# A change to a kernel

A Trainium2 kernel in raw Bass. Each change is traced through the code before it is run; then its result is given, and at the end why.

## The inputs

The reference program's inputs, by name, type and shape:

~~~text
L0_attn_x: float32 [2, 512, 256]
L0_attn_in_proj_w: float32 [10272, 256]
L0_attn_conv_w: float32 [6144, 1, 4]
L0_attn_conv_b: float32 [6144]
L0_attn_dt_bias: float32 [32]
L0_attn_A_log: float32 [32]
L0_attn_D: float32 [32]
L0_attn_norm_w: float32 [4096]
L0_attn_out_proj_w: float32 [256, 4096]
L0_ffn_expert_bias: float32 [8]
L0_ffn_gate_w: float32 [8, 256]
L0_ffn_w1: float32 [8, 128, 256]
L0_ffn_w2: float32 [8, 256, 128]
L0_ffn_w3: float32 [8, 128, 256]
L0_ffn_sw1: float32 [128, 256]
L0_ffn_sw2: float32 [256, 128]
L0_ffn_sw3: float32 [128, 256]
L0_c: float32 [2, 256]
L0_wmod: float32 [256, 1536]
L1_attn_Wq: float32 [128, 256]
L1_attn_Wk: float32 [128, 256]
L1_attn_Wv: float32 [256, 256]
L1_attn_Wo: float32 [256, 256]
L1_ffn_w_shared1: float32 [256, 176]
L1_ffn_w_shared2: float32 [176, 256]
L1_ffn_w1: float32 [8, 256, 176]
L1_ffn_w2: float32 [8, 176, 256]
L1_ffn_w_router: float32 [256, 8]
L1_c: float32 [2, 256]
L1_wmod: float32 [256, 1536]
~~~

## The kernel

This version passes the check below. Parts that the changes do not touch are left out, as marked.

~~~python
from contextlib import ExitStack
import concourse.bass as bass
from concourse import mybir
B, S, D = 2, 512, 256
T = B * S
P = 128
KT = D // P
NT = T // P
TB = S // P
H = 32
G = 8
NG = 8
HG = H // NG
LN_EPS = 1e-5
RMS_EPS = 1e-6
E = 8
E1 = E + 1
HID1 = 176
FT = (E1, -(-E1 * HID1 // P))
K = 32
QG = 4
NQ = P // QG
OC = 4 * QG * 5
QB32 = 32
N = B * H
FIRST = 4
ORDER = [HG * k + m for k in list(range(0, NG, 2)) + list(range(1, NG, 2)) for m in range(HG)]
NEG = -3.0e38
CST = 3 * P + H + E * E + QG + 2 * K
C_STACK = 3 * P
C_LOWER = C_STACK + H
C_BLOCK = C_LOWER + E * E
C_IOTA = C_BLOCK + QG
CH = 8
PIECES = 3
def build_block(nc, io, stop=None):
    fp32, bf16, i32 = mybir.dt.float32, mybir.dt.bfloat16, mybir.dt.int32
    ALU = mybir.AluOpType
    ACT = mybir.ActivationFunctionType
    ctx = ExitStack()
    with ctx:
        def sb(name, shape, dt=fp32):
            return ctx.enter_context(nc.sbuf_tensor(name, shape, dt))
        def sem(name):
            return ctx.enter_context(nc.semaphore(name))
        bank = [ctx.enter_context(nc.psum_tensor(f"bank{n}", [P, 512], fp32)) for n in range(8)]
# ... lines 47 to 63 left out
        rstd = sb("rstd", [P, NT])
        nwt = sb("nwt", [P, 3, NT])
        router = sb("router", [P, 2, KT, E])
        later = ExitStack()
        resident_sb = sb
        scan = ctx.enter_context(ExitStack())
        def sb(name, shape, dt=fp32):
            return scan.enter_context(nc.sbuf_tensor(name, shape, dt))
        dtv = sb("dtv", [P, NT, H])
        cs = sb("cs", [P, NT, H])
        dec = sb("dec", [P, NT, H])
        etot = sb("etot", [P, NT, H])
        csb = sb("csb", [P, 2, S])
        csd = nc.dram_tensor("csd", (B, H, S), fp32, kind="Internal").ap()
        wbs = sb("wbs", [P, 2, G, 512], bf16)
        CB = sb("CB", [P, G, TB, P])
        Btok = sb("Btok", [P, G, TB, P])
        CT = sb("CT", [P, G, S])
        BT = sb("BT", [P, S])
        ug = sb("ug", [P, 2, S])
        wA = sb("wA", [P, 4, 512])
        wAh = wA[:, :, :].bitcast(bf16).rearrange("p a (n c) -> p a n c", c=2)[:, :, :, 1]
        wAl = sb("wAl", [P, 2, 512], bf16)
        wB = sb("wB", [P, 2, HG, D])
        chn = sb("chn", [P, H, CH])
        u = sb("u", [P, 2, S])
        thx = sb("thx", [P, 2, S])
        thg = sb("thg", [P, S])
        gs = sb("gs", [P, 4, S])
        rel = sb("rel", [P, S])
        scb = gs[:, 0:2, :].rearrange("p a (b n) -> p (a b) n", n=P)
        Em = sb("Em", [P, 2, S - P])
        Mm = sb("Mm", [P, 2, S])
        dtmp = Mm[:, :, :].rearrange("p a (b t h) -> p (a b) t h", t=NT, h=H)
        csq = dtmp[:, 0].rearrange("p t h -> p (t h)")
        csr = dtmp[:, 1].rearrange("p t h -> p (t h)")
        xbuf = sb("xbuf", [P, 2 * S + 6 * (S - P)])
        Xdt = xbuf[:, 0:2 * S].rearrange("p (a n) -> p a n", a=2)
        Xw, CE, St = (xbuf[:, 2 * S + 2 * m * (S - P):2 * S + 2 * (m + 1) * (S - P)].rearrange("p (a n) -> p a n", a=2)
                      for m in range(3))
        yv = sb("yv", [P, 2, S])
        def ub(gq, m):
            return (yv if gq < FIRST and gq % 2 else ug)[:, m, :]
        yb = sb("yb", [P, 8, S])
        ysq = sb("ysq", [P, S])
        sqa = sb("sqa", [P, 2, S])
        ssv = sb("ssv", [P, TB])
        rg = sb("rg", [P, TB])
        wm = yb[:, :, :].rearrange("p a b -> p (a b)")[:, 0:KT * 6 * D].rearrange(
            "p (k n) -> p k n", k=KT)
        wm1 = Btok[:, :, :, :].rearrange("p a b c -> p (a b c)")[:, 0:KT * 6 * D].rearrange(
            "p (k n) -> p k n", k=KT)
        wbf = CB[:, :, :, :].rearrange("p a b c -> p a (b c)")
        scb_sign = gs[:, 0:2, :].rearrange("p a b -> p (a b)")
        scan.close()
        def sb(name, shape, dt=fp32):
            return later.enter_context(nc.sbuf_tensor(name, shape, dt))
        sel = sb("sel", [PIECES * E1, sum(FT) * P], bf16)
        F1 = max(FT)
        w13 = sb("w13", [P, F1, 512])
        w13s = sb("w13s", [P, 2, F1, 512], bf16)
        w2 = sb("w2", [P, F1, D])
        w2s = sb("w2s", [P, 2, F1, D], bf16)
        selw = w2[0:PIECES * E1, :, :].rearrange("p f d -> p (f d)")[:, 0:sum(FT) * P]
        pr = sb("pr", [P, NT, E])
        prb = sb("prb", [P, NT, E])
        rank = sb("rank", [P, NT, E])
        cmpa = sb("cmpa", [P, NT, E, E])
        cmpb = sb("cmpb", [P, NT, E, E])
        comb = sb("comb", [P, NT, E1])
        cpt = sb("cpt", [P, NT, E1])
        cpb = sb("cpb", [P, NT, PIECES, E1], bf16)
        cbT = sb("cbT", [PIECES * E1, T], bf16)
        r1 = sb("r1", [P, NT])
        sS = sb("sS", [P, 2, S])
        ua = sb("ua", [P, 2, S])
        uc = sb("uc", [P, 2, S])
        fth = sb("fth", [P, 2, S])
        fg = sb("fg", [P, S])
        hf = sb("hf", [P, 3, S])
        hfh = hf[:, :, :].bitcast(bf16).rearrange("p f (n c) -> p f n c", c=2)[:, :, :, 1]
        hfl = sb("hfl", [P, 3, S], bf16)
        xo = sb("xo", [P, TB, D])
        zerob = sb("zerob", [P, P + S], bf16)
        later.close()
        def sb(name, shape, dt=fp32):
            return ctx.enter_context(nc.sbuf_tensor(name, shape, dt))
# ... lines 151 to 167 left out
        PV = sb("PV", [P, TB, PIECES, P, 4], bf16)
# ... lines 169 to 172 left out
        OH = sb("OH", [P, TB, 2, NQ, P], bf16)
# ... lines 174 to 176 left out
        VW = sb("VW", [P, 2, 4 * (OC + QG * 5)])
# ... lines 178 to 189 left out
        names = ("d_cst d_x d_c d_wm0 d_wm1 d_small d_wbc d_out "
# ... lines 191 to 193 left out
                 "bcp_done wbs_hi wbs_done idb_done "
                 "c_proj c_raw c_step c_th c_bc c_mm c_evac c_cbm d_chn "
                 "wsplit wo_done px raw_done tr_x xdt_done pg thg_done gs_done e_done rel_done L_done "
                 "M_done c0_done cv_step thx_done xT_done xw_done ce_done ps rc_step py yc_done "
                 "yb_done ysq_done sq_add ssq_done out_done rg_step oa_done "
                 "x1_done "
# ... lines 200 to 209 left out
        QB, VB = (0, 1, 3, 4), (2, 5)
        GB = (0, 4)
        block = ctx.enter_context(nc.Block())
        NWT = 11
        ROOT = 12
        def rsqrt_steps(dve, out, v, tmp, step, first):
            n = first
            nc.vector.tensor_scalar(tmp[0].bitcast(i32), v.bitcast(i32), 1, None,
                                    ALU.logical_shift_right).then_inc(step, 1)
            dve.wait_ge(step, n + 1)
            nc.vector.tensor_scalar(out.bitcast(i32), tmp[0].bitcast(i32), -1.0, float(0x5f3759df),
                                    ALU.mult, ALU.add).then_inc(step, 1)
            n = 2
# ... lines 223 to 233 left out
        def head(n):
            return (n, n // H, ORDER[n % H]) if 0 <= n < N else None
        def out_tile(s):
            m = s - 6
            return (m % TB, m // TB) if 0 <= m < N else None
        def former(gq):
            b, g = gq // G, gq % G
            return H * (b - 1) + ORDER.index(H - G + g) + 1 if b else 0
        @block.sync
        def _(sp):
# ... lines 244 to 254 left out
            def load_slot(s):
                if h0 := head(s):
                    n, b, hid = h0
                    if n > 1:
                        sp.wait_ge(q["rel_done"], n - 1)
                    sp.dma_start(csb[:, n % 2, :], csd[b, hid].partition_broadcast(P)).then_inc(d_cb[n % 2], 16)
                    if n > 3:
                        sp.wait_ge(q["pg"], n - 3)
                    sp.dma_start(wA[:, n % 4, :], io["win"][hid]).then_inc(d_wA[n % 4], 16)
                if s % HG == HG - 1 and (h3 := head(s - 3)):
                    n, b, hid = h3
                    k = n // HG
                    if k > 1:
                        sp.wait_ge(q["out_done"], TB * (k - 1))
                    sp.dma_start(wB[:, k % 2], io["wob"][hid:hid + HG].rearrange("h p d -> p h d")).then_inc(d_wB[k % 2], 16)
            sp.wait_ge(q["csr_done"], 1)
            for b in range(B):
# ... lines 272 to 275 left out
            def experts_load(L):
                n = FT[L]
                if L == 0:
                    sp.wait_ge(q["x1_done"], 1)
                else:
                    sp.wait_ge(q["a_x"], B)
                sp.dma_start(selw, io["sel"]).then_inc(q["d_sel"], 16)
                sp.dma_start(w13[:, 0:n, 0:io[f"w13_{L}"].shape[2]], io[f"w13_{L}"]).then_inc(q["d_w13"], 16)
                sp.wait_ge(q["sel_done"], L + 1)
                sp.dma_start(w2[:, 0:n, :], io[f"w2_{L}"]).then_inc(q["d_w2"], 16)
            def store():
                sp.dma_start(io["out"].rearrange("(t p) d -> p t d", p=P), x_sb[:]).then_inc(q["d_out"], 16)
                sp.wait_ge(q["d_out"], 16)
# ... lines 289 to 310 left out
        def _(pe):
            def modulation(L):
                w = (wm, wm1)[L]
                pe.wait_ge(q[f"d_wm{L}"], 16)
                for n, m in enumerate((0, 1, 3, 4)):
                    for ft in range(KT):
                        o = (n * KT + ft) * B
                        for kt in range(KT):
                            last = nc.tensor.matmul(
                                bank[4][:, o:o + B], w[:, kt, m * D + ft * P:m * D + (ft + 1) * P],
                                sc[:, (L * KT + kt) * B:(L * KT + kt + 1) * B],
                                start=kt == 0, stop=kt == KT - 1)
                last.then_inc(q["modp_done"], 1)
            def gates():
                for L in range(2):
                    w = (wm, wm1)[L]
                    for n, m in enumerate((2, 5)):
                        for b in range(B):
                            o = (L * 2 + n) * B + b
                            for kt in range(KT):
                                last = nc.tensor.matmul(
                                    bank[o // 2][:, (o % 2) * D:(o % 2 + 1) * D],
                                    scb[:, (L * KT + kt) * B + b, :], w[:, kt, m * D:(m + 1) * D],
                                    start=kt == 0, stop=kt == KT - 1)
                last.then_inc(q["gmod_done"], 1)
            pe.wait_ge(q["sc_done"], 1)
            modulation(0)
            def transposed_rows(n):
                for b in range(B):
                    pe.wait_ge(q["xh_done"], n * B + b + 1)
                    for ft in range(KT):
                        for t in range(TB):
                            last = nc.tensor.transpose(
                                bank[b * KT + ft][:, t * P:(t + 1) * P],
                                acc[:, b * TB + t, ft * P:(ft + 1) * P], ident)
                        last.then_inc(q["tr_done"], 1)
# ... lines 347 to 367 left out
            def split_product(out, wpart, hpart):
                n = 0
                for a, c in ((0, 0), (0, 1), (1, 0)):
                    for kt in range(KT):
                        last = nc.tensor.matmul(out, wpart(a, kt), hpart(c, kt), start=n == 0, stop=n == 5)
                        n += 1
                return last
            def group_half(gq, m, out):
                b, g = gq // G, gq % G
                return split_product(
                    out, lambda a, kt: wbs[:, a, g, (m * KT + kt) * P:(m * KT + kt + 1) * P],
                    lambda a, kt: hTs[:, a, kt, b * S:(b + 1) * S])
            def turn_keys(out):
                for t in range(TB):
                    last = nc.tensor.transpose(out[:, t * P:(t + 1) * P], BT[:, t * P:(t + 1) * P], ident)
                last.then_inc(q["c_mm"], 1)
            def meet(gq, out):
                for t in range(TB):
                    last = nc.tensor.matmul(out[:, t * P:(t + 1) * P], BT[:, t * P:(t + 1) * P],
                                            CT[:, gq % G, t * P:(t + 1) * P], start=True, stop=True)
                last.then_inc(q["c_mm"], 1)
            def first_rows(gq):
                if gq == 1:
                    pe.wait_ge(q["mods_done"], 2)
                if gq > 1:
                    pe.wait_ge(q["c_step"], 6 * gq - 6)
                for m in range(2):
                    group_half(gq, m, bank[GB[gq % 2] + m][:, :]).then_inc(q["c_proj"], 1)
            def first_products(gq):
                pe.wait_ge(q["c_bc"], 2 * gq + 2)
                if gq:
                    pe.wait_ge(q["c_evac"], 2 * gq)
                turn_keys(bank[3])
                meet(gq, bank[2])
            def group_slot(s):
# ... lines 403 to 405 left out
                if r == 0:
                    pe.wait_ge(q["c_evac"], 2 * gq)
                    if s == 0:
                        pe.wait_ge(q["csr_done"], 1)
# ... lines 410 to 417 left out
                if r == 3:
                    pe.wait_ge(q["c_evac"], 2 * gq + 1)
                    pe.wait_ge(q["c_bc"], 2 * gq + 2)
                    meet(gq, bank[7])
            def scan_slot(s):
                h0, h1, h2, e = head(s), head(s - 1), head(s - 2), out_tile(s)
                if h0:
# ... lines 425 to 427 left out
                    if n == 0:
                        pe.wait_ge(q["c_step"], 6 * (FIRST - 1))
                    else:
                        pe.wait_ge(q["cv_step"], 3 * n)
# ... lines 432 to 442 left out
                if h1:
# ... lines 444 to 447 left out
                    else:
                        pe.wait_ge(q["c_evac"], 2 * FIRST)
                    for t in range(TB):
                        last = nc.tensor.transpose(bank[2][:, t * P:(t + 1) * P],
# ... lines 452 to 462 left out
                if e:
                    t, k = e
                    if t == 0:
                        pe.wait_ge(q["wo_done"], HG * (k + 1))
                        pe.wait_ge(q["yb_done"], HG * (k + 1))
                    if TB * k + t:
                        pe.wait_ge(q["oa_done"], TB * k + t)
# ... lines 470 to 473 left out
                if h1:
                    n = h1[0]
                    pe.wait_ge(q["xdt_done"], n + 1)
                    pe.wait_ge(q["M_done"], n + 1)
                    if n:
                        pe.wait_ge(q["yc_done"], n)
                    else:
                        pe.wait_ge(q["c_step"], 6 * FIRST)
                    for c in range(TB):
                        nc.tensor.matmul(bank[5][:, c * P:(c + 1) * P], Xdt[:, n % 2, c * P:(c + 1) * P],
# ... lines 484 to 525 left out
                def number(f, b):
                    return (FT[0] * B if L else 0) + nf * b + f
                def products(m):
                    f, b, par = m % nf, m // nf, m % 2
                    n = number(f, b)
                    if n > 1:
                        pe.wait_ge(q["fa_done"], n - 1)
                    pe.wait_ge(q["fw_done"], (FT[0] if L else 0) + f + 1)
                    for m in range(w13n):
                        split_product(bank[3 * par + m][:, :],
                                      lambda a, kt: w13s[:, a, f, (m * KT + kt) * P:(m * KT + kt + 1) * P],
                                      lambda a, kt: hTs[:, a, kt, b * S:(b + 1) * S])
                def select(m):
                    f, b = m % nf, m // nf
                    o = (FT[0] * P if L else 0) + f * P
                    nc.tensor.matmul(bank[3 * (m % 2) + 2][:, :], sel[:, o:o + P],
                                     cbT[:, b * S:(b + 1) * S], start=True, stop=True).then_inc(q["fu"], 1)
                def rows_out(m):
                    f, b = m % nf, m // nf
                    pe.wait_ge(q["w2_done"], (FT[0] if L else 0) + f + 1)
                    pe.wait_ge(q["fhs_done"], number(f, b) + 1)
                    for t in range(TB):
                        for a, c in ((0, 0), (0, 1), (1, 0)):
                            last = nc.tensor.matmul(bank[6 + t // 2][:, (t % 2) * D:(t % 2 + 1) * D],
                                                    (hfh, hfl)[a][:, m % 3, t * P:(t + 1) * P], w2s[:, c, f, :],
                                                    start=False, stop=False, skip_group_check=True)
                    last.then_inc(q["fout"], 1)
# ... lines 553 to 616 left out
                    def spread(i, n):
                        c = NQ * b + 4 * n + i
                        if c > 3:
                            pe.wait_ge(q["a_arg"], c - 3)
                        nc.tensor.matmul(
                            bank[QB[i]][:, :], selQ[:, 4 * (n % 2) + i, :, :].rearrange("p k h -> p (k h)"),
                            qst[:, n // 2, b, :], start=True, stop=True).then_inc(q["a_Q"], 1)
                    def weigh(i, n, par):
                        c = NQ * b + 4 * n + i
                        if i == 0:
                            m = NQ // 4 * b + n
                            pe.wait_ge(q["a_vwt"], m + 1)
                            if not (type(m) is int and m < 2):
                                pe.wait_ge(q["a_oc"], m - 1)
                        pe.wait_ge(q["a_E"], c + 1)
                        nc.tensor.matmul(bank[VB[par]][0:OC, :], VW[:, par, i * OC:(i + 1) * OC], Ex[:, i, :],
                                         start=i == 0, stop=i == 3).then_inc(q["a_PV"], 1)
                    def turn(n, par):
                        m = NQ // 4 * b + n
                        if not (type(m) is int and m == 0):
                            pe.wait_ge(q["a_O5"], m)
                        pe.wait_ge(q["a_oc"], m + 1)
                        for t in range(TB):
                            last = nc.tensor.transpose(bank[6][:, t * OC:(t + 1) * OC],
                                                       oc[:, par, t * P:(t + 1) * P], ident[0:OC, 0:OC])
                        last.then_inc(q["a_oT"], 1)
                    def attend(n, par):
                        for i in range(4):
                            spread(i, n)
                            if i == 3:
                                weigh(0, n, par)
                            elif type(n) is not int or n:
                                weigh(i + 1, n - 1, 1 - par)
                            if i == 0 and (type(n) is not int or n > 1):
                                turn(n - 2, par)
# ... lines 652 to 703 left out
        def _(act):
            act.wait_ge(q["d_c"], 16)
            nc.scalar.activation(sc[:], cT[:], ACT.Tanh, scale=0.5).then_inc(q["thc_done"], 1)
            def modulate(n, L):
                act.wait_ge(q["mods_done"], L + 1)
                for b in range(B):
                    for ft in range(KT):
                        act.wait_ge(q["tr_done"], 4 * n + b * KT + ft + 1)
                        nc.scalar.activation(hT[:, ft, b * S:(b + 1) * S], bank[b * KT + ft][:, :], ACT.Identity,
                                             bias=mods[:, L, 2 * (n % 2), ft, b:b + 1],
                                             scale=mods[:, L, 2 * (n % 2) + 1, ft, b:b + 1]).then_inc(q["hT_done"], 1)
            modulate(0, 0)
            act.wait_ge(q["d_wbc"], 16)
            nc.scalar.activation(wbs[:, 0], wbf, ACT.Copy).then_inc(q["wbs_hi"], 1)
            act.wait_ge(q["dtz_done"], 2)
            nc.scalar.activation(dtmp[:, 1], dtmp[:, 1], ACT.Exp).then_inc(q["act_seq"], 1)
            act.wait_ge(q["act_seq"], 1)
            nc.scalar.activation(dtmp[:, 1], dtmp[:, 1], ACT.Ln, bias=1.0).then_inc(q["act_seq"], 1)
            nc.scalar.activation(small[:, H:2 * H], small[:, H:2 * H], ACT.Exp).then_inc(q["act_seq"], 1)
            act.wait_ge(q["dex_done"], 1)
            nc.scalar.activation(dec[:], dec[:], ACT.Exp).then_inc(q["e_dt"], 1)
            nc.scalar.activation(etot[:], etot[:], ACT.Exp).then_inc(q["e_dt"], 1)
            def group_taps(gq, m, pa):
                last = nc.scalar.activation(ub(gq, m), pa, ACT.Identity, scale=bcp[:, gq % G, m, 3:4],
                                            bias=bcp[:, gq % G, m, 4:5])
                last.then_inc(q["c_raw"], 1)
            def group_tanh(gq, m):
                if gq:
                    act.wait_ge(q["c_bc"], 2 * gq - 1 + m)
                nc.scalar.activation(thx[:, m, :], ub(gq, m), ACT.Tanh).then_inc(q["c_th"], 1)
            def keep_keys(gq, pa):
                act.wait_ge(q["c_mm"], 2 * gq + 1)
                if former(gq):
                    act.wait_ge(q["ps"], former(gq))
                nc.scalar.activation(Btok[:, gq % G, :, :].rearrange("p t n -> p (t n)"), pa, ACT.Copy)\
                    .then_inc(q["c_evac"], 1)
            def keep_meet(gq, pa):
                act.wait_ge(q["c_mm"], 2 * gq + 2)
                if former(gq):
                    act.wait_ge(q["M_done"], former(gq))
                nc.scalar.activation(CB[:, gq % G, :, :].rearrange("p t n -> p (t n)"), pa, ACT.Copy)\
                    .then_inc(q["c_evac"], 1)
            def first_rows(gq):
                if gq > 1:
                    act.wait_ge(q["c_bc"], 2 * gq - 2)
                act.wait_ge(q["c_proj"], 2 * gq + 2)
                for m in range(2):
                    group_taps(gq, m, bank[GB[gq % 2] + m][:, :])
            def first_tanh(gq):
                act.wait_ge(q["c_step"], 6 * gq + 6)
                for m in range(2):
                    group_tanh(gq, m)
            def first_evac(gq):
                keep_keys(gq, bank[3][:, :])
                keep_meet(gq, bank[2][:, :])
            def group_slot(s):
                gq, r = FIRST + s // 4, s % 4
                if gq >= B * G:
                    return
# ... lines 763 to 774 left out
                    group_tanh(gq, 1)
                    keep_keys(gq, bank[7][:, :])
                if r == 3:
                    keep_meet(gq, bank[7][:, :])
            def scan_slot(s):
                h0, h1, h2 = head(s), head(s - 1), head(s - 2)
                def since(name, n):
                    if n > 0:
                        act.wait_ge(q[name], n)
                if h1:
                    n = h1[0]
                    since("gs_done", n)
                    act.wait_ge(q["pg"], n + 1)
                    nc.scalar.activation(thg[:], bank[1][:, :], ACT.Tanh, scale=0.5).then_inc(q["thg_done"], 1)
                if h0:
                    n, b, hid = h0
                    since("xT_done", n - 1)
                    act.wait_ge(q["px"], n + 1)
                    nc.scalar.activation(u[:, n % 2, :], bank[0][:, :], ACT.Identity, scale=chn[:, hid, 3:4],
                                         bias=chn[:, hid, 4:5]).then_inc(q["raw_done"], 1)
                if h1:
                    n, b, hid = h1
                    since("py", n - 1)
                    since("xw_done", n - 1)
                    act.wait_ge(q["tr_x"], n + 1)
                    for t in range(TB):
                        last = nc.scalar.activation(Xdt[:, n % 2, t * P:(t + 1) * P], bank[2][:, t * P:(t + 1) * P],
                                                    ACT.Copy, scale=dtv[:, b * TB + t, hid:hid + 1])
                    last.then_inc(q["xdt_done"], 1)
                if h0:
                    n, b, hid = h0
                    since("ce_done", n - 1)
                    act.wait_ge(d_cb[n % 2], 16 * (n // 2 + 1))
                    nc.scalar.activation(Em[:, n % 2, :], csb[:, n % 2, P:S], ACT.Exp).then_inc(q["e_done"], 1)
                    since("L_done", n)
                    for t in range(TB):
                        last = nc.scalar.activation(rel[:, t * P:(t + 1) * P], csb[:, n % 2, t * P:(t + 1) * P], ACT.Relu,
                                                    scale=-1.0, bias=cs[:, b * TB + t, hid:hid + 1])
                    last.then_inc(q["rel_done"], 1)
                if h2:
                    n = h2[0]
                    k, m = n // HG, n % HG
                    since(*(("sq_add", 3 * k + m - 1) if m else ("ssq_done", k - 1)))
                    act.wait_ge(q["yb_done"], n + 1)
                    nc.scalar.activation(ysq[:] if m else sqa[:, k % 2, :], yb[:, n % 8, :], ACT.Square)\
                        .then_inc(q["ysq_done"], 1)
                if h0:
                    n = h0[0]
                    if n:
                        act.wait_ge(q["M_done"], n)
                    else:
                        act.wait_ge(q["c_evac"], 2 * FIRST)
                    act.wait_ge(q["rel_done"], n + 1)
                    nc.scalar.activation(bank[3][:, :], rel[:], ACT.Exp, scale=-1.0).then_inc(q["L_done"], 1)
                    since("xT_done", n)
                    if h1:
                        act.wait_ge(q["xdt_done"], h1[0] + 1)
                    act.wait_ge(q["cv_step"], 3 * n + 3)
                    nc.scalar.activation(bank[2][:, :], u[:, n % 2, :], ACT.Tanh, scale=0.5).then_inc(q["thx_done"], 1)
                group_slot(s)
            act.wait_ge(q["bcp_done"], 1)
            act.wait_ge(q["d_chn"], 16)
            first_rows(0)
            first_rows(1)
            first_tanh(0)
            for gq in range(1, FIRST):
                if gq + 1 < FIRST:
                    first_rows(gq + 1)
                first_tanh(gq)
                first_evac(gq - 1)
            first_evac(FIRST - 1)
            for s in range(N + 2):
                scan_slot(s)
            if stop == 0:
                return
            def experts(L):
                n0, nf = 2 * L + 1, FT[L]
                w = 512 if L == 0 else 256
                base = FT[0] * B if L else 0
                modulate(n0, L)
                act.wait_ge(q["d_w13"], 16 * (L + 1))
                if L:
                    act.wait_ge(q["a_x"], B)
                def high_half(f):
                    nc.scalar.activation(w13s[:, 0, f, 0:w], w13[:, f, 0:w], ACT.Copy).then_inc(q["fw_hi"], 1)
                for f in range(2 if L == 0 else nf):
                    high_half(f)
                if L == 0:
                    act.wait_ge(q["rt_p"], 1)
                    nc.scalar.activation(pr[:].rearrange("p t e -> p (t e)"), bank[6][:, 0:NT * E], ACT.Tanh,
                                         scale=0.5).then_inc(q["rt_act"], 1)
                    for f in range(2, nf):
                        high_half(f)
                else:
                    act.wait_ge(q["rt_dve"], 1)
                    nc.scalar.activation(pr[:], pr[:], ACT.Exp).then_inc(q["rt_act"], 1)
                act.wait_ge(q["d_w2"], 16 * (L + 1))
                for f in range(nf):
                    nc.scalar.activation(w2s[:, 0, f, :], w2[:, f, :], ACT.Copy).then_inc(q["w2_hi"], 1)
                def hidden(m):
                    n, par = base + m, m % 2
                    def since(name, m):
                        if m > 0:
                            act.wait_ge(q[name], m)
                    since("fh_done", n - 1)
                    act.wait_ge(q["fu"], n + 1)
                    if L == 0:
                        nc.scalar.activation(sS[:, par, :], bank[3 * par + 2][:, :], ACT.Copy).then_inc(q["fs_c"], 1)
                        act.wait_ge(q["fa_done"], n + 1)
                        nc.scalar.activation(fth[:, par, :], ua[:, par, :], ACT.Tanh, scale=0.5)\
                            .then_inc(q["fth_done"], 1)
                    else:
                        nc.scalar.activation(fth[:, par, :], bank[3 * par][:, :], ACT.Tanh, scale=0.5)\
                            .then_inc(q["fth_done"], 1)
                for m in range(B * nf):
# ... lines 890 to 893 left out
            def heads():
# ... lines 895 to 937 left out
                def turned(b):
                    act.wait_ge(q["a_attT"], b + 1)
                    for kt in range(KT):
                        last = nc.scalar.activation(attT[:, kt, :], bank[kt][:, :], ACT.Copy)
                    last.then_inc(q["a_attc"], 1)
                pieces(0, lambda: None)
                for b in range(B):
                    def part(i, n):
                        c = NQ * b + 4 * n + i
                        if not (type(c) is int and c < 4):
                            act.wait_ge(q["a_arg"], c - 3)
                        act.wait_ge(q["a_Q"], c + 1)
                        nc.scalar.activation(tb_[:, i, :], bank[QB[i]][:, :], ACT.Identity,
                                             scale=scl[:, bass.ds(4 * n + i, 1), 1:2].squeeze(1)).then_inc(q["a_tb"], 1)
                    def grow(i, n):
                        c = NQ * b + 4 * n + i
                        if not (type(c) is int and c < 4):
                            act.wait_ge(q["a_PV"], c - 3)
                        act.wait_ge(q["a_arg"], c + 1)
                        nc.scalar.activation(Ex[:, i, :], arg[:, i, :], ACT.Exp).then_inc(q["a_E"], 1)
                    def keep(n, par):
                        m = NQ // 4 * b + n
                        if not (type(m) is int and m < 2):
                            act.wait_ge(q["a_oT"], m - 1)
                        act.wait_ge(q["a_PV"], 4 * m + 4)
                        nc.scalar.activation(oc[:, par, :], bank[VB[par]][0:OC, :], ACT.Copy).then_inc(q["a_oc"], 1)
                    def attend(n, par):
                        for i in range(4):
                            part(i, n)
                            if i > 1 or type(n) is not int or n:
                                grow((i - 2) % 4, n if i > 1 else n - 1)
                        if type(n) is not int or n:
                            keep(n - 1, 1 - par)
# ... lines 971 to 991 left out
        def _(dve):
            count = [0]
            def link(ins):
                count[0] += 1
                ins.then_inc(q["dve_seq"], 1)
                dve.wait_ge(q["dve_seq"], count[0])
            dve.wait_ge(q["thc_done"], 1)
            link(nc.vector.scalar_tensor_tensor(out=sc[:], in0=sc[:], scalar=1.0, in1=cT[:], op0=ALU.add, op1=ALU.mult))
            nc.vector.tensor_scalar(sc[:], sc[:], 0.5, None, ALU.mult).then_inc(q["sc_done"], 1)
            dve.wait_ge(q["sc_done"], 1)
            nc.vector.tensor_copy(scb, sc[:].unsqueeze(2).to_broadcast([P, 2 * KT * B, P])).then_inc(q["scb_done"], 1)
            dve.wait_ge(q["d_cst"], 16)
            nc.vector.tensor_copy(identb[:], ident).then_inc(q["idb_done"], 1)
            def row_stats(b0, b1):
                for t in range(b0 * TB, b1 * TB):
                    last = nc.vector.bn_stats(stats[:, t, :], x_sb[:, t, :])
                link(last)
                for t in range(b0 * TB, b1 * TB):
                    last = nc.vector.bn_aggr(mv[:, t, :], stats[:, t, :])
                link(last)
                part = slice(b0 * TB, b1 * TB)
                link(nc.vector.tensor_scalar(nwt[:, 2, part], mv[:, part, 1], LN_EPS, None, ALU.add))
            def row_roots(b0, b1):
                part = slice(b0 * TB, b1 * TB)
                rsqrt_steps(dve, rstd[:, part], nwt[:, 2, part], (nwt[:, 0, part], nwt[:, 1, part]), q["dve_seq"],
                            count[0])
                count[0] += NWT
            def normal_rows(b0, b1):
                for b in range(b0, b1):
                    for t in range(b * TB, (b + 1) * TB):
                        last = nc.vector.tensor_scalar(acc[:, t, :], x_sb[:, t, :], mv[:, t, 0:1], rstd[:, t:t + 1],
                                                       ALU.subtract, ALU.mult)
                    last.then_inc(q["xh_done"], 1)
            def normalise(b0, b1):
                row_stats(b0, b1)
                row_roots(b0, b1)
                normal_rows(b0, b1)
            def split_rows(n):
                for b in range(B):
                    for ft in range(KT):
                        dve.wait_ge(q["hT_done"], 4 * n + b * KT + ft + 1)
                        part = slice(b * S, (b + 1) * S)
                        link(nc.vector.tensor_copy(hTs[:, 0, ft, part], hT[:, ft, part]))
                        nc.vector.tensor_tensor(hTs[:, 1, ft, part], hT[:, ft, part], hTs[:, 0, ft, part],
                                                ALU.subtract).then_inc(q["hts_done"], 1)
            def take_modulation(L):
                dve.wait_ge(q["modp_done"], L + 1)
                link(nc.vector.tensor_copy(mods[:, L].rearrange("p b c d -> p (b c d)"), bank[4][:, 0:16]))
                for m in (1, 3):
                    last = nc.vector.tensor_scalar(mods[:, L, m], mods[:, L, m], 1.0, None, ALU.add)
                last.then_inc(q["mods_done"], 1)
# ... lines 1043 to 1066 left out
            def clamp_gates(L):
                dve.wait_ge(q["gm_done"], 4)
                gv = gm[:, L].rearrange("p b c d -> p (b c d)")
                sg = (scb_sign, ex_sign)[L]
                link(nc.vector.tensor_scalar(sg, gv, 0.0, 2.0, ALU.is_ge, ALU.mult))
                link(nc.vector.scalar_tensor_tensor(out=gv, in0=gv, scalar=-1.0, in1=gv, op0=ALU.mult, op1=ALU.max))
                link(nc.vector.tensor_scalar(gv, gv, 0.25, None, ALU.max))
                link(nc.vector.scalar_tensor_tensor(out=gv, in0=sg, scalar=-1.0, in1=gv, op0=ALU.add, op1=ALU.mult))
            dve.wait_ge(q["dcs_done"], 1)
# ... lines 1076 to 1085 left out
            def group_tap(gq, m, d, pa):
                o = ub(gq, m)[:, d:S]
                nc.vector.scalar_tensor_tensor(out=o, in0=pa[:, 0:S - d], scalar=bcp[:, gq % G, m, 3 - d:4 - d],
                                               in1=o, op0=ALU.mult, op1=ALU.add).then_inc(q["c_step"], 1)
            def keys(gq):
                if gq:
                    dve.wait_ge(q["c_mm"], 2 * gq)
                dve.wait_ge(q["c_th"], 2 * gq + 1)
                nc.vector.scalar_tensor_tensor(out=BT[:], in0=thx[:, 0, :], scalar=1.0, in1=ub(gq, 0),
                                               op0=ALU.add, op1=ALU.mult).then_inc(q["c_bc"], 1)
            def queries(gq):
                if former(gq):
                    dve.wait_ge(q["ce_done"], former(gq))
                dve.wait_ge(q["c_th"], 2 * gq + 2)
                nc.vector.scalar_tensor_tensor(out=CT[:, gq % G, :], in0=thx[:, 1, :], scalar=1.0,
                                               in1=ub(gq, 1), op0=ALU.add, op1=ALU.mult)\
                    .then_inc(q["c_bc"], 1)
            def first_group(gq):
                dve.wait_ge(q["c_raw"], 2 * gq + 2)
                for d in (1, 2, 3):
                    for m in range(2):
                        if d > 1:
                            dve.wait_ge(q["c_step"], 6 * gq + 2 * (d - 2) + m + 1)
                        group_tap(gq, m, d, bank[GB[gq % 2] + m])
                dve.wait_ge(q["c_step"], 6 * gq + 6)
                keys(gq)
                queries(gq)
            def group_slot(s):
                gq, r = FIRST + s // 4, s % 4
                if gq >= B * G or r == 3:
                    return
# ... lines 1117 to 1126 left out
            def scan_slot(s):
                h0, h1, h2, e = head(s), head(s - 1), head(s - 2), out_tile(s)
                def since(name, n):
                    if n > 0:
                        dve.wait_ge(q[name], n)
                def root(*steps):
                    if e and e[0] == 0:
                        for k in steps:
                            root_step(k, e[1])
                if h1:
                    n, b, hid = h1
                    since("py", n - 1)
                    dve.wait_ge(q["L_done"], n + 1)
                    if n % H % (H // 2) < HG:
                        dve.wait_ge(q["c_cbm"], G * b + hid % G + 1)
                    nc.vector.tensor_tensor(Mm[:, n % 2, :], CB[:, hid % G, :, :].rearrange("p t n -> p (t n)"),
                                            bank[3][:, :], ALU.mult).then_inc(q["M_done"], 1)
                    since("yb_done", n - 3)
                    dve.wait_ge(q["thg_done"], n + 1)
# ... lines 1146 to 1148 left out
                def tap(d):
                    if h0:
                        n, b, hid = h0
                        dve.wait_ge(q["cv_step"], 3 * n + d - 1) if d > 1 else dve.wait_ge(q["raw_done"], n + 1)
                        nc.vector.scalar_tensor_tensor(out=u[:, n % 2, d:S], in0=bank[0][:, 0:S - d],
                                                       scalar=chn[:, hid, 3 - d:4 - d],
                                                       in1=u[:, n % 2, d:S],
                                                       op0=ALU.mult, op1=ALU.add).then_inc(q["cv_step"], 1)
# ... lines 1157 to 1175 left out
                    dve.wait_ge(q["py"], n + 1)
                    nc.vector.scalar_tensor_tensor(out=yv[:, n % 2, :], in0=xT[:, n % 4, :],
                                                   scalar=chn[:, hid, 5:6], in1=bank[5][:, :],
                                                   op0=ALU.mult, op1=ALU.add).then_inc(q["yc_done"], 1)
                root(2)
                tap(1)
                root(3)
                tap(2)
                root(4)
                tap(3)
                state(0)
                root(5)
                state(1)
                root(6)
                state(2)
                root(7, 8)
                if h0:
                    n = h0[0]
                    since("yc_done", n - 3)
                    dve.wait_ge(q["thx_done"], n + 1)
                    dve.wait_ge(q["cv_step"], 3 * n + 3)
                    nc.vector.scalar_tensor_tensor(out=xT[:, n % 4, :], in0=bank[2][:, :], scalar=1.0, in1=u[:, n % 2, :],
                                                   op0=ALU.add, op1=ALU.mult).then_inc(q["xT_done"], 1)
                root(9, 10, 11)
                if e:
                    t, k = e
                    if t == 0:
                        dve.wait_ge(q["rg_step"], ROOT * (k + 1))
                    if TB * k + t:
                        dve.wait_ge(q["oa_done"], TB * k + t)
                    dve.wait_ge(q["out_done"], TB * k + t + 1)
                    row = k // NG * TB + t
                    nc.vector.scalar_tensor_tensor(out=acc[:, row, :], in0=bank[6][:, 0:D], scalar=rg[:, t:t + 1],
                                                   in1=acc[:, row, :], op0=ALU.mult, op1=ALU.add).then_inc(q["oa_done"], 1)
                group_slot(s)
            def root_step(k, ng):
                step, base = q["rg_step"], ROOT * ng
                if ng or k:
                    dve.wait_ge(step, base + k)
                t0, t1 = nwt[:, 0, 0:TB], nwt[:, 1, 0:TB]
                if k == 0:
                    dve.wait_ge(q["ssq_done"], ng + 1)
                    ins = nc.vector.tensor_scalar(ssv[:], bank[4][:, S - P:S - P + TB], 1.0 / (HG * P), 16 * RMS_EPS,
                                                  ALU.mult, ALU.add)
                elif k == 1:
                    ins = nc.vector.tensor_scalar(t0.bitcast(i32), ssv[:].bitcast(i32), 1, None,
                                                  ALU.logical_shift_right)
                elif k == 2:
                    if ng:
                        dve.wait_ge(q["oa_done"], TB * ng)
                    ins = nc.vector.tensor_scalar(rg[:].bitcast(i32), t0.bitcast(i32), -1.0, float(0x5f3759df),
                                                  ALU.mult, ALU.add)
                elif k % 3 == 0:
                    ins = nc.vector.tensor_tensor(t0, rg[:], rg[:], ALU.mult)
                elif k % 3 == 1:
                    ins = nc.vector.scalar_tensor_tensor(out=t1, in0=t0, scalar=-0.5, in1=ssv[:], op0=ALU.mult,
                                                         op1=ALU.mult)
                else:
                    ins = nc.vector.scalar_tensor_tensor(out=rg[:], in0=t1, scalar=1.5, in1=rg[:], op0=ALU.add,
                                                         op1=ALU.mult)
                ins.then_inc(step, 1)
            dve.wait_ge(q["e_dt"], 2)
            dve.wait_ge(q["bcp_done"], 1)
            for gq in range(FIRST):
                first_group(gq)
            clamp_gates(0)
            for s in range(N + 6):
                scan_slot(s)
            dve.wait_ge(q["oa_done"], TB * NG * B)
            for b in range(B):
                part = slice(b * TB, (b + 1) * TB)
                link(nc.vector.tensor_tensor(acc[:, part, :], acc[:, part, :],
                                             gm[:, 0, 0, b, :].unsqueeze(1).to_broadcast([P, TB, D]), ALU.mult))
            nc.vector.tensor_tensor(x_sb[:], x_sb[:], acc[:], ALU.add).then_inc(q["x1_done"], 1)
            dve.wait_ge(q["x1_done"], 1)
            if stop == 0:
                return
            def experts(L):
                n0, nf = 2 * L + 1, FT[L]
                base = FT[0] * B if L else 0
                normalise(L, B)
                dve.wait_ge(q["d_sel"], 16 * (L + 1))
                nc.vector.tensor_copy(sel[:], selw).then_inc(q["sel_done"], 1)
                nc.vector.memset(zerob[:], 0.0).then_inc(q["zb_done"], 1)
                split_rows(n0)
                if L == 0:
                    dve.wait_ge(q["rt_act"], 1)
                    link(nc.vector.tensor_scalar(pr[:], pr[:], 0.5, 0.5, ALU.mult, ALU.add))
                    link(nc.vector.tensor_tensor(prb[:], pr[:],
                                                 small[:, 2 * H:2 * H + E].unsqueeze(1).to_broadcast([P, NT, E]), ALU.add))
                    crit = prb
                else:
                    dve.wait_ge(q["rt_p"], 2)
                    z = bank[6][:, 0:NT * E].rearrange("p (t e) -> p t e", t=NT)
                    link(nc.vector.tensor_reduce(r1[:], z, mybir.AxisListType.X, ALU.max))
# ... lines 1271 to 1303 left out
                    def since(name, m):
                        if type(m) is not int or m > 0:
                            dve.wait_ge(q[name], m)
# ... lines 1307 to 1333 left out
                def add_experts(b):
                    dve.wait_ge(q["fout"], base + nf * (b + 1))
                    for m in range(2):
                        last = nc.vector.tensor_tensor(xo[:, 2 * m:2 * m + 2, :],
                                                       bank[6 + m][:, :].rearrange("p (t d) -> p t d", t=2),
                                                       gm[:, L, 1, b, :].unsqueeze(1).to_broadcast([P, 2, D]), ALU.mult)
                    link(last)
                    part = slice(b * TB, (b + 1) * TB)
                    nc.vector.tensor_tensor(x_sb[:, part, :], x_sb[:, part, :], xo[:], ALU.add).then_inc(q["xf_done"], 1)
                    dve.wait_ge(q["xf_done"], L * B + b + 1)
# ... lines 1344 to 1351 left out
            def heads():
# ... lines 1353 to 1365 left out
                TK = 4 + 2 * (K // 8)
                def choice_starts(b):
                    dve.wait_ge(q["a_qkc"], 2 * b + 1)
                    if b:
                        dve.wait_ge(q["a_code"], b)
                    nc.vector.tensor_copy(wk[:, 0, 0, ::-1], ks[:, b, :]).then_inc(tk[0], 1)
                    nc.vector.tensor_scalar(wk[:, 1, 0, :], ks[:, b, :], -1.0, None, ALU.mult).then_inc(tk[1], 1)
                def extremes(b):
                    for side in range(2):
                        dve.wait_ge(tk[side], TK * b + 1)
                        if b:
                            dve.wait_ge(q["a_ext"], 2 * b)
                        nc.vector.max(e8[:, side, :], wk[:, side, 0, :]).then_inc(q["a_e8"], 1)
                    for side in range(2):
                        dve.wait_ge(q["a_e8"], 2 * b + side + 1)
                        nc.vector.tensor_scalar(ext[:, b, side:side + 1], e8[:, side, 0:1],
                                                2.0 * side - 1.0, None, ALU.mult).then_inc(q["a_ext"], 1)
                def next_eight(b, r, par):
                    for side in range(2):
                        dve.wait_ge(tk[side], TK * b + 2 * r + 1)
                        nc.vector.max(m8[:, side, par, :], wk[:, side, par, :]).then_inc(tk[side], 1)
                def strike_eight(b, r, par):
                    for side in range(2):
                        dve.wait_ge(tk[side], TK * b + 2 * r + 2)
                        nc.vector.match_replace(wk[:, side, 1 - par, :], m8[:, side, par, :],
                                                wk[:, side, par, :], NEG).then_inc(tk[side], 1)
                def choice_ends(b, part):
                    done = TK * b + 1 + 2 * (K // 8)
                    for side in range(2):
# ... lines 1395 to 1400 left out
                        else:
                            ins = nc.vector.scalar_tensor_tensor(out=code[:, side, :], in0=rk[:, side, :],
                                                                 scalar=float(side * K), in1=hit[:, side, :],
                                                                 op0=ALU.add, op1=ALU.mult)
                        ins.then_inc(tk[side], 1)
                    if part == 2:
                        for side in range(2):
# ... lines 1408 to 1412 left out
                def add_heads(b):
                    dve.wait_ge(q["a_out"], b + 1)
                    for m in range(2):
                        last = nc.vector.tensor_tensor(xo1[:, 2 * m:2 * m + 2, :],
                                                       bank[m][:, :].rearrange("p (t d) -> p t d", t=2),
                                                       gm[:, 1, 0, b, :].unsqueeze(1).to_broadcast([P, 2, D]), ALU.mult)
                    link(last)
                    part = slice(b * TB, (b + 1) * TB)
                    nc.vector.tensor_tensor(x_sb[:, part, :], x_sb[:, part, :], xo1, ALU.add).then_inc(q["a_x"], 1)
                    dve.wait_ge(q["a_x"], b + 1)
# ... lines 1423 to 1460 left out
                    def value_weights(n, par):
                        c = NQ // 4 * b + n
                        if not (type(c) is int and c < 2):
                            dve.wait_ge(q["a_PV"], 4 * c - 4)
                        for side in range(2):
                            last = nc.vector.tensor_copy(VWd[:, par, :, :, 2 * side:2 * side + 2],
                                                         gams[:, bass.ds(4 * n, 4), side, :, 2:4])
                        last.then_inc(q["a_vwt"], 1)
                    def least(i, n):
                        c = NQ * b + 4 * n + i
                        if not (type(c) is int and c < 4):
                            dve.wait_ge(q["a_E"], c - 3)
                        dve.wait_ge(q["a_tb"], c + 1)
                        nc.vector.scalar_tensor_tensor(out=arg[:, i, :], in0=bank[QB[i]][:, :],
                                                       scalar=scl[:, bass.ds(4 * n + i, 1), 0:1].squeeze(1),
                                                       in1=tb_[:, i, :], op0=ALU.mult, op1=ALU.min)\
                            .then_inc(q["a_arg"], 1)
                    def collect(n):
                        dve.wait_ge(q["a_oT"], NQ // 4 * b + n + 1)
                        nc.vector.tensor_copy(
                            O5[:, :, bass.ds(16 * n, 16), :].rearrange("p t h c -> p t (h c)"),
                            bank[6][:, 0:TB * OC].rearrange("p (t x) -> p t x", t=TB)).then_inc(q["a_O5"], 1)
# ... lines 1483 to 1539 left out
        def _(pool):
            count = [0]
            def link(ins):
                count[0] += 1
                ins.then_inc(q["pool_seq"], 1)
                pool.wait_ge(q["pool_seq"], count[0])
            pool.wait_ge(q["d_small"], 64)
            nc.gpsimd.tensor_scalar(bcp[:], bcp[:], 0.5, None, ALU.mult).then_inc(q["bcp_done"], 1)
            pool.wait_ge(q["wbs_hi"], 1)
            nc.gpsimd.tensor_tensor(wbs[:, 1], wbf, wbs[:, 0], ALU.subtract).then_inc(q["wbs_done"], 1)
# ... lines 1550 to 1552 left out
            def mask(gq):
                pool.wait_ge(q["c_evac"], 2 * gq + 2)
                cb = CB[:, gq % G, :, :]
                nc.gpsimd.tensor_tensor(cb, cb, tri.unsqueeze(1).to_broadcast([P, TB, P]), ALU.mult)\
                    .then_inc(q["c_cbm"], 1)
            def scan_slot(s):
                h0, h1, h2 = head(s), head(s - 1), head(s - 2)
                def since(name, n):
                    if n > 0:
                        pool.wait_ge(q[name], n)
# ... lines 1563 to 1626 left out
            def heads():
# ... lines 1628 to 1631 left out
                for b in range(B):
                    def piece(m, done, out, n, qq):
                        pool.wait_ge(q[done], 4 * b + n + 1)
                        view = pvr[:, qq, :].rearrange("p (t h) -> p t h", t=TB)
                        return nc.gpsimd.tensor_tensor(view if out is None else out, view, PV[:, :, m, :, qq], ALU.subtract)
                    for n, qq in enumerate((2, 3, 0, 1)):
                        piece(0, "a_p0", None, n, qq).then_inc(q["a_p1"], 1)
                    for n, qq in enumerate((2, 3, 0, 1)):
                        piece(1, "a_p2", PV[:, :, 2, :, qq], n, qq).then_inc(q["a_pv"], 1)
# ... lines 1641 to 1649 left out
def kernel(**inputs):
# ... lines 1651 to 1653 left out
    def a(name):
        return np.asarray(inputs[name])
    f32 = np.float32
    I, GN = H * P, G * P
    rows = a("L0_attn_in_proj_w")
    def km(w):
        n, m, _ = w.shape
        return w.reshape(n, m, KT, P).transpose(3, 0, 2, 1)
# ... lines 1662 to 1678 left out
    stack = np.concatenate([np.tile(np.eye(H, dtype=f32), (PIECES, 1)), np.zeros((P - PIECES * H, H), f32)])
# ... lines 1680 to 1701 left out
    feeds = {
        "sel": np.tile(sel, (PIECES, 1)), "w13_0": w13_0, "w2_0": w2_0, "w13_1": w13_1, "w2_1": w2_1,
# ... lines 1704 to 1713 left out
    io = {n: nc.dram_tensor(f"in_{n}", v.shape, mybir.dt.from_np(v.dtype), kind="ExternalInput").ap()
          for n, v in feeds.items()}
    io["out"] = nc.dram_tensor("out", (T, D), mybir.dt.float32, kind="ExternalOutput").ap()
# ... lines 1717 to 1720 left out
~~~

## The check

Each version is built for the chip and then run in the instruction-level simulator with its race detector on. The run must end, and the outputs must be finite and agree with the reference within bounds. A version can fail by a data race, a semaphore race, a deadlock, NaN or inf, wrong values, a read of memory that it has not written, or a refusal by the build. The simulator fills memory that was never written with NaN and refuses most reads of bytes that still belong to an earlier tile.

## Change 1, to the kernel above

~~~diff
--- before.py
+++ after.py
@@ -107,7 +107,6 @@
         yb = sb("yb", [P, 8, S])
         ysq = sb("ysq", [P, S])
         sqa = sb("sqa", [P, 2, S])
-        ssv = sb("ssv", [P, TB])
         rg = sb("rg", [P, TB])
         wm = yb[:, :, :].rearrange("p a b -> p (a b)")[:, 0:KT * 6 * D].rearrange(
             "p (k n) -> p k n", k=KT)
@@ -1212,13 +1211,13 @@
                 step, base = q["rg_step"], ROOT * ng
                 if ng or k:
                     dve.wait_ge(step, base + k)
-                t0, t1 = nwt[:, 0, 0:TB], nwt[:, 1, 0:TB]
+                v, t0, t1 = (bank[6][:, D + m * TB:D + (m + 1) * TB] for m in range(3))
                 if k == 0:
                     dve.wait_ge(q["ssq_done"], ng + 1)
-                    ins = nc.vector.tensor_scalar(ssv[:], bank[4][:, S - P:S - P + TB], 1.0 / (HG * P), 16 * RMS_EPS,
+                    ins = nc.vector.tensor_scalar(v, bank[4][:, S - P:S - P + TB], 1.0 / (HG * P), 16 * RMS_EPS,
                                                   ALU.mult, ALU.add)
                 elif k == 1:
-                    ins = nc.vector.tensor_scalar(t0.bitcast(i32), ssv[:].bitcast(i32), 1, None,
+                    ins = nc.vector.tensor_scalar(t0.bitcast(i32), v.bitcast(i32), 1, None,
                                                   ALU.logical_shift_right)
                 elif k == 2:
                     if ng:
@@ -1226,9 +1225,9 @@
                     ins = nc.vector.tensor_scalar(rg[:].bitcast(i32), t0.bitcast(i32), -1.0, float(0x5f3759df),
                                                   ALU.mult, ALU.add)
                 elif k % 3 == 0:
-                    ins = nc.vector.tensor_tensor(t0, rg[:], rg[:], ALU.mult)
+                    ins = nc.vector.tensor_tensor(t0, v, rg[:], ALU.mult)
                 elif k % 3 == 1:
-                    ins = nc.vector.scalar_tensor_tensor(out=t1, in0=t0, scalar=-0.5, in1=ssv[:], op0=ALU.mult,
+                    ins = nc.vector.scalar_tensor_tensor(out=t1, in0=t0, scalar=-0.5, in1=rg[:], op0=ALU.mult,
                                                          op1=ALU.mult)
                 else:
                     ins = nc.vector.scalar_tensor_tensor(out=rg[:], in0=t1, scalar=1.5, in1=rg[:], op0=ALU.add,
~~~

### Trace

1. The hunks.
   - Hunk 1 drops the SBUF tensor `ssv`, [P, 4] fp32. Nothing is added.
   - Hunk 2 replaces `t0`, `t1` (slices of `nwt`) by `v, t0, t1`, three slices of `bank[6]`. With D = 256 and TB = 4 these are columns 256:260, 260:264 and 264:268. Step 0 now writes `v`, and step 1 reads `v` and writes `t0`.
   - Hunk 3 makes steps 3, 6, 9 compute `t0 = v * rg`, and steps 4, 7, 10 compute `t1 = t0 * -0.5 * rg`. Step 5, 8, 11 lines are unchanged but read the new `t1`.

2. Names. Is `ssv` still used in the printed lines? Its uses were in steps 0, 1 and the k % 3 == 1 step, and all three are rewritten. `nwt` stays for `row_stats` and `row_roots`. Freeing 16 bytes per partition cannot cause a lack of space.

3. Arithmetic. Before: t0 = rg², t1 = rg² · (−0.5) · ssv, rg = (t1 + 1.5) · rg. After: t0 = v · rg, t1 = −0.5 · v · rg². The product is the same apart from rounding, so the values hold if the memory does.

4. Operands. The Trainium skill's PSUM page allows a VectorE instruction at most one PSUM tensor input, and 4-byte writes. Step 0 reads `bank[4]` and writes bank 6. Step 1 reads `v`. Step 2 reads `t0`. Step 3 reads `v` and SBUF `rg`. Step 4 reads `t0` and `rg`, and step 5 reads `t1` and `rg`. Each has one PSUM input; the writes are fp32 or int32 on 4-byte addresses. Legal.

5. Order inside the chain. For ng = 0, k = 1 waits for rg_step ≥ 1, k = 2 for ≥ 2, and so on up to k = 11 for ≥ 11; for ng = 1 the base is 12. Each step waits for its predecessor, so every scratch read follows its write, and the first read of `v`, `t0` and `t1` finds written words.

6. Who else uses bank 6 in the scan? DVE reads `bank[6][:, 0:D]` into `acc` after `out_done`, so the output tile that PE accumulates for `e = (t, k)` sits in columns 0:256 of bank 6. The matmul lines themselves (470 to 473) are left out, but the reader and its `out_done` wait identify their destination. The columns are disjoint from 256:268, yet all 128 partitions and the bank are shared. The PSUM page says a TensorE write and a VectorE access in one bank and quadrant collide even at disjoint columns.

7. Is the tile with t = 0 ordered against the root chain? Take slot s = 6: `out_tile(6)` gives m = 0, e = (0, 0).
   - PE waits `wo_done` ≥ 4 and `yb_done` ≥ 4. The `oa_done` wait is skipped, since TB·k + t = 0. No printed wait names `rg_step`.
   - DVE in slot 6 runs root steps 2 to 11 between taps and `state` calls. Step 0 waits `ssq_done` ≥ 1 and later steps wait on `rg_step`. The `out_done` ≥ 1 wait comes only after `root(9, 10, 11)`, in the following `if e:`.
   
   So DVE touches bank 6 before it has waited for the tile, and PE can write the tile without waiting for the chain.

8. Could another chain order them in slot 6? The DVE wait `py` ≥ n + 1 ahead of `root(2)` sits with `yv` and concerns an earlier head; the excerpt hides the line that sets n. By the buffer uses it is h2 = head 4, whose `py` PE issues before the slot-6 output tile. DVE's later wait for `thx_done` of head 6 leads to ACT and to `cv_step`, not to completion of the tile. In the other direction, `yb_done` ≥ 4 covers heads 0 to 3, done before the slot's root chain ends. Neither side closes the question.

9. Middle trip, k = 1, s = 10: PE waits `oa_done` ≥ 4, which DVE reaches in slot 9 with tile (3, 0). Root steps 12 to 23 in slot 10 come after that increment, so PE may again write tile (0, 1) while they run. The last trip, k = 15, s = 66, has the same shape with `oa_done` ≥ 60.

10. Tiles t = 1 to 3: PE waits `oa_done` ≥ 4k + t, which follows DVE's `rg_step` ≥ 12(k + 1) wait at t = 0. Those tiles are ordered after the chain. Only t = 0 is exposed.

11. Data effect: a starting matmul clears written-bits, not the bytes of columns 256:268, so the simulated values may remain right. No wait was added, hence no new deadlock.

12. Weighing. The one fault is in bank 6: PE writes output tile (0, k) while DVE reads and writes scratch there, with no printed semaphore ordering them, once per group from slot 6 on. The old SBUF scratch did not share that bank. The left-out lines 470 to 473 could hold a further wait, but their place suggests only the product. The forecast is a PSUM bank conflict reported by the race detector.

Verdict before the run: it fails with a data race (chance of passing: 5 in 100).

### Result

The version failed with a data race.

~~~text
PsumBankConflict: PSUM bank conflict (core 0): DVE WRITE(bank6) and the earlier PE WRITE(bank6) both use PSUM bank 6, partitions 0-31, and nothing orders them: the earlier instruction is PE instruction #356 and engine DVE is only synchronized with PE instructions through #345.
Prior Instruction I-840 :  PE Matmult out=[dt.float32@bank6_set:[[512, 128], [1, 256]]] in=[dt.float32@wB_set+768:[[2048, 128], [1, 256]], dt.float32@yb_set+1536:[[4096, 128], [1, 128]]] start_tensor_calc=False stop_tensor_calc=True tile_size=(128, 128) tile_position=(0, 0)  update:S[out_done]++1
Current Instruction I-9568 : DVE TensorScalarPtr wait:S[ssq_done]>=1 out=[dt.float32@bank6_set+256:[[512, 128], [1, 4]]] in=[dt.float32@bank4_set+384:[[512, 128], [1, 4]], 0.001953125, 0.000016] op0=AluOpType.mult reverse0=False op1=AluOpType.add reverse1=False apply_transpose=False is_tensor_scalar_addr=False is_scalar_tensor_tensor=False is_tensor_tensor_scan=False negate_second_output=False  update:S[rg_step]++1
~~~

## Trying a fix

Step 7 found this fault: PE #356, `stop_tensor_calc=True` with `out_done`, is output tile (0, 0); the DVE write at `bank6_set+256` is root step 0. Its `ssq_done` wait reaches only PE #345. A DVE wait for `out_done` at `TB * ng + 1` closes it, since step 10 orders later tiles.

~~~diff
--- before.py
+++ after.py
@@ -1215,4 +1215,5 @@
                 if k == 0:
                     dve.wait_ge(q["ssq_done"], ng + 1)
+                    dve.wait_ge(q["out_done"], TB * ng + 1)
                     ins = nc.vector.tensor_scalar(v, bank[4][:, S - P:S - P + TB], 1.0 / (HG * P), 16 * RMS_EPS,
                                                   ALU.mult, ALU.add)
~~~

Every scratch access of group ng now follows tile (0, ng), and the next bank 6 write waits for `oa_done`, which follows the chain. The new risk is a deadlock, if PE in left-out lines needs later DVE work before that tile. In the failing run PE #356 came before root step 0 without such work, and the slots repeat with period HG, so a deadlock is unlikely. The rewritten products keep one PSUM input each. Chance of passing: 88 in 100.

The patched version passed the check.

The pass confirms that one DVE wait before root step 0 orders the scratch against tile (0, ng), and that no deadlock follows; the patched version was not run on a chip. It cures the fault and keeps the scratch in bank 6 with the new products. It gives up the overlap of the root chain with that tile's matmuls. That "`ssq_done` wait reaches only PE #345" is a reading: the message names no semaphore for #345.

## Why change 1 failed

The rule comes from the message and from the Trainium skill's PSUM page: TensorE and VectorE must not touch one bank and quadrant together, even at disjoint columns. Before the change the scratch lay in SBUF, and DVE's printed use of bank 6 in the scan came after its `out_done` wait.

A chip would be harmed if the accesses overlap: that page reports `PSUM_COLLISION` and mostly dropped VectorE writes (disjoint columns against a VectorE write on one host only). Not run there.

The trace in hindsight. Step 7 decided it, with step 6.

Step 6 took the tile's destination, and step 8 the head behind `py`, from left-out lines; step 7 saw only steps 2 to 11 of the chain called. The message settles the destination, shows step 0 itself in conflict, and shows no hidden wait reaching #356.

The later groups in step 9 (k = 1 at s = 10, k = 15 at s = 66) recount correctly, but the failing run stopped at the first pair. The patched version ran through all of them without a report. Its pass also bears out steps 3 and 4 on the products and operands. Step 11's thought that values might stay right without the order was not run.

To carry over. When scratch moves from SBUF into unused columns of a PSUM bank, list every other engine's access to that bank in the same 32-partition quadrants and find the semaphore wait that orders each; disjoint columns order nothing.
